# Reordering of the epilogue after the last attention step across the tensor, scalar, vector and GpSimd queues, with the semaphore waits adjusted to match

A Trainium2 kernel in raw Bass, reviewed for correctness before it was run.

## The reference

~~~python
import numpy as np
import jax
import jax.numpy as jnp
def _softmax(x, axis=-1):
    return jax.nn.softmax(x, axis=axis)
def _gelu(x):
    return jax.nn.gelu(x, approximate=True)
def _silu(x):
    return jax.nn.silu(x)
def _sigmoid(x):
    return jax.nn.sigmoid(x)
def _layernorm(x, axis=-1, eps=1e-05):
    m = jnp.mean(x, axis=axis, keepdims=True)
    v = jnp.var(x, axis=axis, keepdims=True)
    return (x - m) / jnp.sqrt(v + eps)
def _scatter_add(tgt, idx, src, axis=0):
    return tgt.at[idx].add(src)
def _segment_sum(src, seg, n):
    return jax.ops.segment_sum(src, seg, n)
kernel_name = 'mk_adaln_d1_jaxref_r8_1dbc68'
def setup_inputs(seed: int=0):
    np.random.seed(seed)
    _w = jnp.asarray
    def _L0_attn_setup():
        import jax, jax.numpy as jnp
        import numpy as np
        D_MODEL = 128
        NUM_HEADS = 16
        HEAD_DIM = D_MODEL // NUM_HEADS
        WINDOW_SIZE = 64
        SCALE = float(np.sqrt(HEAD_DIM))
        key = jax.random.key(seed)
        k1, k2, k3 = jax.random.split(key, 3)
        B, S = (4, 256)
        x = jax.random.normal(k1, (B, S, D_MODEL), dtype=jnp.float32)
        W_qkv = jax.random.normal(k2, (3 * D_MODEL, D_MODEL), dtype=jnp.float32) * (1.0 / np.sqrt(D_MODEL))
        W_o = jax.random.normal(k3, (D_MODEL, D_MODEL), dtype=jnp.float32) * (1.0 / np.sqrt(D_MODEL))
        return {'x': x, 'W_qkv': W_qkv, 'W_o': W_o}
    _L0_attn_in = _L0_attn_setup()
    def _L0_ffn_setup():
        import jax, jax.numpy as jnp
        import numpy as np
        H = 128
        I = 64
        E = 8
        TOPK = 2
        NGROUP = 4
        TOPKG = 2
        SCALE = 1.0
        B, S = (4, 128)
        def _gate(xf, gate_weight, bias):
            T = xf.shape[0]
            logits = xf @ gate_weight.T
            scores = jax.nn.sigmoid(logits)
            scores_for_choice = scores + bias[None, :]
            gsz = E // NGROUP
            grp = scores_for_choice.reshape(T, NGROUP, gsz)
            group_scores = jax.lax.top_k(grp, 2)[0].sum(-1)
            _, group_idx = jax.lax.top_k(group_scores, TOPKG)
            rows = jnp.arange(T)[:, None]
            group_mask = jnp.zeros((T, NGROUP), xf.dtype).at[rows, group_idx].set(1.0)
            score_mask = jnp.broadcast_to(group_mask[:, :, None], (T, NGROUP, gsz)).reshape(T, E)
            tmp_scores = jnp.where(score_mask > 0, scores_for_choice, 0.0)
            _, topk_idx = jax.lax.top_k(tmp_scores, TOPK)
            topk_weight = jnp.take_along_axis(scores, topk_idx, axis=1)
            if TOPK > 1:
                topk_weight = topk_weight / (topk_weight.sum(-1, keepdims=True) + 1e-20)
            topk_weight = topk_weight * SCALE
            return (topk_idx, topk_weight)
        key = jax.random.key(seed)
        k0, k1, k2, k3, k4 = jax.random.split(key, 5)
        return {'hidden_states': jax.random.normal(k0, (B, S, H), jnp.float32), 'gate_weight': jax.random.normal(k1, (E, H), jnp.float32) * (1.0 / np.sqrt(H)), 'e_score_correction_bias': jnp.zeros((E,), jnp.float32), 'gate_proj': jax.random.normal(k2, (E, I, H), jnp.float32) * 0.02, 'up_proj': jax.random.normal(k3, (E, I, H), jnp.float32) * 0.02, 'down_proj': jax.random.normal(k4, (E, H, I), jnp.float32) * 0.02}
    _L0_ffn_in = _L0_ffn_setup()
    _L0_c = _w((lambda *s: np.random.randn(*s).astype(np.float32) * 0.05)(8, 128))
    _L0_wmod = _w((lambda *s: np.random.randn(*s).astype(np.float32) * 0.05)(128, 6 * 128) * 128 ** (-0.5))
    _d = {'L0_attn_x': _L0_attn_in['x'], 'L0_attn_W_qkv': _L0_attn_in['W_qkv'], 'L0_attn_W_o': _L0_attn_in['W_o'], 'L0_ffn_gate_weight': _L0_ffn_in['gate_weight'], 'L0_ffn_e_score_correction_bias': _L0_ffn_in['e_score_correction_bias'], 'L0_ffn_gate_proj': _L0_ffn_in['gate_proj'], 'L0_ffn_up_proj': _L0_ffn_in['up_proj'], 'L0_ffn_down_proj': _L0_ffn_in['down_proj'], 'L0_c': _L0_c, 'L0_wmod': _L0_wmod}
    _x0 = _d['L0_attn_x']
    _d['L0_attn_x'] = jax.random.normal(jax.random.fold_in(jax.random.key(seed), 1), (8, 256, 128), dtype=_x0.dtype)
    del _x0
    return _d
def reference(L0_attn_x, L0_attn_W_qkv, L0_attn_W_o, L0_ffn_gate_weight, L0_ffn_e_score_correction_bias, L0_ffn_gate_proj, L0_ffn_up_proj, L0_ffn_down_proj, L0_c, L0_wmod):
    def _L0_attn_ref(x, W_qkv, W_o):
        import jax, jax.numpy as jnp
        import numpy as np
        D_MODEL = 128
        NUM_HEADS = 16
        HEAD_DIM = D_MODEL // NUM_HEADS
        WINDOW_SIZE = 64
        SCALE = float(np.sqrt(HEAD_DIM))
        B, S, _ = x.shape
        qkv = jnp.einsum('bsd,ed->bse', x, W_qkv)
        qkv = qkv.reshape(B, S, 3, NUM_HEADS, HEAD_DIM)
        qkv = jnp.transpose(qkv, (2, 0, 3, 1, 4))
        Q, K, V = (qkv[0], qkv[1], qkv[2])
        idx = jnp.arange(S)
        half = WINDOW_SIZE // 2
        mask = jnp.abs(idx[:, None] - idx[None, :]) <= half
        scores = jnp.einsum('bhqd,bhkd->bhqk', Q, K) / SCALE
        scores = jnp.where(mask[None, None], scores, -jnp.inf)
        attn = jax.nn.softmax(scores, axis=-1)
        out = jnp.einsum('bhqk,bhkd->bhqd', attn, V)
        out = jnp.transpose(out, (0, 2, 1, 3)).reshape(B, S, D_MODEL)
        return jnp.einsum('bsd,ed->bse', out, W_o)
    def _L0_ffn_ref(hidden_states, gate_weight, e_score_correction_bias, gate_proj, up_proj, down_proj):
        import jax, jax.numpy as jnp
        import numpy as np
        H = 128
        I = 64
        E = 8
        TOPK = 2
        NGROUP = 4
        TOPKG = 2
        SCALE = 1.0
        B, S = (4, 128)
        def _gate(xf, gate_weight, bias):
            T = xf.shape[0]
            logits = xf @ gate_weight.T
            scores = jax.nn.sigmoid(logits)
            scores_for_choice = scores + bias[None, :]
            gsz = E // NGROUP
            grp = scores_for_choice.reshape(T, NGROUP, gsz)
            group_scores = jax.lax.top_k(grp, 2)[0].sum(-1)
            _, group_idx = jax.lax.top_k(group_scores, TOPKG)
            rows = jnp.arange(T)[:, None]
            group_mask = jnp.zeros((T, NGROUP), xf.dtype).at[rows, group_idx].set(1.0)
            score_mask = jnp.broadcast_to(group_mask[:, :, None], (T, NGROUP, gsz)).reshape(T, E)
            tmp_scores = jnp.where(score_mask > 0, scores_for_choice, 0.0)
            _, topk_idx = jax.lax.top_k(tmp_scores, TOPK)
            topk_weight = jnp.take_along_axis(scores, topk_idx, axis=1)
            if TOPK > 1:
                topk_weight = topk_weight / (topk_weight.sum(-1, keepdims=True) + 1e-20)
            topk_weight = topk_weight * SCALE
            return (topk_idx, topk_weight)
        Bv, Sv, Hv = hidden_states.shape
        xf = hidden_states.reshape(-1, Hv).astype(jnp.float32)
        topk_idx, topk_weight = _gate(xf, gate_weight.astype(jnp.float32), e_score_correction_bias.astype(jnp.float32))
        y = jnp.zeros_like(xf)
        for e in range(E):
            combine_w = jnp.where(topk_idx == e, topk_weight, 0.0).sum(-1)
            g = xf @ gate_proj[e].T
            u = xf @ up_proj[e].T
            o = jax.nn.silu(g) * u @ down_proj[e].T
            y = y + combine_w[:, None] * o
        return y.reshape(Bv, Sv, Hv)
    x = L0_attn_x
    mod = (_silu(L0_c) @ L0_wmod).reshape(L0_c.shape[0], 6, 1, -1)
    sa, ca, ga, sb, cb, gb = (mod[:, 0], mod[:, 1], mod[:, 2], mod[:, 3], mod[:, 4], mod[:, 5])
    ga = (2 * (ga >= 0) - 1) * jnp.maximum(jnp.abs(ga), 0.25)
    gb = (2 * (gb >= 0) - 1) * jnp.maximum(jnp.abs(gb), 0.25)
    h = _layernorm(x, axis=-1) * (1 + ca) + sa
    x = x + ga * _L0_attn_ref(h, L0_attn_W_qkv, L0_attn_W_o)
    h = _layernorm(x, axis=-1) * (1 + cb) + sb
    x = x + gb * _L0_ffn_ref(h, L0_ffn_gate_weight, L0_ffn_e_score_correction_bias, L0_ffn_gate_proj, L0_ffn_up_proj, L0_ffn_down_proj)
    return x
_drawn_inputs = setup_inputs
def setup_inputs(seed=0):
    import zlib
    import numpy as np
    out = dict(_drawn_inputs(seed))
    spreads = {'L0_ffn_e_score_correction_bias': (0.0, 0.8)}
    factors = {'L0_ffn_gate_weight': 8.0,
     'L0_ffn_gate_proj': 8.0,
     'L0_ffn_up_proj': 8.0,
     'L0_ffn_down_proj': 8.0}
    for name, (base, spread) in spreads.items():
        noise = np.random.default_rng([zlib.crc32(name.encode()), seed]).standard_normal(out[name].shape)
        drawn = base * np.exp(spread * noise) if base else spread * noise
        out[name] = jnp.asarray(drawn.astype(out[name].dtype))
    for name, factor in factors.items():
        out[name] = (out[name] * factor).astype(out[name].dtype)
    return out
~~~

## The kernel before

This version passed the check below.

Parts that the change does not touch are left out, as marked.

~~~python
from contextlib import ExitStack
import numpy as np
import concourse.bass as bass
from concourse import mybir
ALU = mybir.AluOpType
ACT = mybir.ActivationFunctionType
AX = mybir.AxisListType
F32 = mybir.dt.float32
F32R = mybir.dt.float32r
BF16 = mybir.dt.bfloat16
B, S, D = 8, 256, 128
H, DH = 16, 8
HALF = 32
KB = 32
NKB = S // KB
WIN = KB + 2 * HALF
G = D // KB
NHG = H // G
BANKKB = 4
SC = BANKKB * WIN
VW = G * DH + G
OP = 64
XBUF = 4
E, I = 8, 64
NT = S // 128
EI = E * I
NC_ = EI // 128
NG, GSZ = 4, 2
TOPK = TOPKG = 2
EPS = 1e-5
GATE_MIN = 0.25
MASKED = -1e30
BANK = 512
GROUP_STEPS = 4 + 4
ROUTE = GROUP_STEPS + 1 + 4 + 4
MODS = 6
SA, CA, GA, SB, CB, GB = range(MODS)
C_ID = 0
C_MASK = C_ID + 128
C_NI = C_MASK + 2 * KB
C_ONES = C_NI + KB
C_DEN = C_ONES + 128
C_HEAD = C_DEN + G
C_LG = C_HEAD + G
C_LE = C_LG + NG * NG
C_END = C_LE + E * E
# ... lines 47 to 63 left out
def program(nc, x, wq, wk, wv, wo, gate_w, bias, w_gu, w_down, c_t, wmod, consts, out):
    with ExitStack() as ctx:
        def sb(name, shape, dt=F32):
            return ctx.enter_context(nc.sbuf_tensor(name, shape, dt))
        def sem(name):
            return ctx.enter_context(nc.semaphore(name))
# ... lines 70 to 120 left out
        ps = ctx.enter_context(nc.psum_tensor("ps", [128, 8, BANK], F32))
# ... lines 122 to 140 left out
        rden_ready, on_ready, x1_ready, ln2_stat, ln2_var, xn2_ready = (
            sem("rden_ready"), sem("on_ready"), sem("x1_ready"), sem("ln2_stat"), sem("ln2_var"), sem("xn2_ready"))
        route_step, cw_ready, gate_a_ready, act_ready, yg_ready = (
            sem("route_step"), sem("cw_ready"), sem("gate_a_ready"), sem("act_ready"), sem("yg_ready"))
        h_ready, q_ready, k_ready, probs_ready, o_ready, ont_ready = (
            sem("h_ready"), sem("q_ready"), sem("k_ready"), sem("probs_ready"), sem("o_ready"), sem("ont_ready"))
# ... lines 147 to 164 left out
        def down_bank(b, t):
            return W1 if b < B - 1 else (OB, W2)[t]
        def value_block(source, g):
            dst = v_bd[g * KB:(g + 1) * KB, source:source + 1, 0:1, g * DH:g * DH + 1]
# ... lines 169 to 203 left out
        def _(pool):
# ... lines 205 to 216 left out
            def weigh_experts(b, t):
                wait(pool, cw_ready, b, 1, 1)
                wait(pool, act_ready, b, NT, t + 1)
                wait(pool, actt_ps, b, NT, 0)
                nc.gpsimd.tensor_tensor(
# ... lines 222 to 226 left out
            def low_part(i):
                wait(pool, h2_hi_ready, i, 1, 1)
                wait(pool, up_ps, i, NT, 0)
                nc.gpsimd.tensor_tensor(h2_lo[:], h2_t[:], h2_hi[:].bitcast(F32), ALU.subtract)\
                  .then_inc(h2_lo_ready, 1)
            def add_output(b):
                wait(pool, yg_ready, b, 1, 1)
                wait(pool, out_stored, b, 16, 0)
                nc.gpsimd.tensor_tensor(out_sb[:], y_g[:], x1[:, b % 2], ALU.add).then_inc(out_ready, 1)
            def step(i, pre, att, tail, ffn):
                if tail:
                    scale_wo(i - 1)
                if ffn:
                    weigh_experts(i - 2, 0)
                    weigh_experts(i - 2, 1)
                if tail:
                    scale_x1(i - 1)
                if pre and i > 0:
                    scale_x(i + 1)
                if tail:
                    low_part(i - 1)
                if ffn:
                    add_output(i - 2)
            nc.gpsimd.memset(minus_half[:], -0.5).then_inc(zeroed, 1)
            nc.gpsimd.memset(q_pad[:], 0.0).then_inc(zeroed, 1)
            nc.gpsimd.memset(v_bd[:], 0.0).then_inc(zeroed, 1)
            nc.gpsimd.memset(o_t[:], 0.0).then_inc(zeroed, 1)
            pool.wait_ge(zeroed, 4)
            scale_x(0)
            scale_x(1)
            pool.wait_ge(w_loaded, 5 * 16)
            nc.gpsimd.tensor_copy(w_hi[:], wgu_sb[:]).then_inc(w_parts, 1)
            pool.wait_ge(w_parts, 1)
            nc.gpsimd.tensor_tensor(w_lo[:], wgu_sb[:], w_hi[:].bitcast(F32), ALU.subtract).then_inc(w_parts, 1)
            steps(step)
            scale_wo(B - 1)
            weigh_experts(B - 2, 0)
            scale_x1(B - 1)
            weigh_experts(B - 2, 1)
            low_part(B - 1)
            add_output(B - 2)
            weigh_experts(B - 1, 0)
            weigh_experts(B - 1, 1)
        @block.scalar
        def _(act_e):
            def modulate_x(b):
                wait(act_e, xt_ps, b, 1, 1)
                wait(act_e, v_ps, b, 1, 0)
                nc.scalar.activation(h_t[:], ps[:, W0, 0:S], ACT.Identity, scale=mod[:, CA, b:b + 1],
                                     bias=mod[:, SA, b:b + 1]).then_inc(h_ready, 1)
            def keep_q(b):
                wait(act_e, qk_ps, b, 1, 1)
                wait(act_e, scores_ps, b, NHG, 0)
                for hg in range(NHG):
                    rows = slice(G * DH * hg, G * DH * (hg + 1))
                    last = nc.scalar.activation(q_pad[rows, hg, HALF:HALF + S], ps[rows, W0, 0:S], ACT.Copy)
                last.then_inc(q_ready, 1)
            def keep_v(b):
                wait(act_e, v_ps, b, 1, 1)
                wait(act_e, pv_ps, b, NHG, 0)
                for source in range(BANKKB):
                    for g in range(G):
                        dst, src = value_block(source, g)
                        last = nc.scalar.activation(dst, src, ACT.Copy)
                last.then_inc(v_ready, 1)
            def modulate_x1(i):
                wait(act_e, h2t_ps, i, 1, 1)
                wait(act_e, up_ps, i, NT, 0)
                nc.scalar.activation(h2_t[:], ps[:, W2, 0:S], ACT.Identity, scale=mod[:, CB, i:i + 1],
                                     bias=mod[:, SB, i:i + 1]).then_inc(h2_ready, 1)
                wait(act_e, h2_ready, i, 1, 1)
                nc.scalar.activation(h2_hi[:], h2_t[:], ACT.Copy).then_inc(h2_hi_ready, 1)
                wait(act_e, logits_ps, i, 1, 1)
                wait(act_e, route_step, i, ROUTE, 0)
                nc.scalar.activation(ex[:].rearrange("p t e -> p (t e)"), ps[:, W2, 0:NT * E], ACT.Exp,
                                     scale=-1.0).then_inc(ex_ready, 1)
            def keep_gates(part):
                wait(act_e, gate_ps, part, 1, 1)
                nc.scalar.activation(gate_row[:, 2 * part:2 * part + 2].rearrange("p b w d -> p (b w d)"),
                                     ps[:, W2 if part == 1 else W1, :], ACT.Copy).then_inc(gate_row_ready, 1)
            def keep_on(i):
                wait(act_e, ont_ps, i, 1, 1)
                nc.scalar.activation(on_t[:], ps[:, W2, 0:S], ACT.Copy).then_inc(ont_ready, 1)
            def exponentials(i, hg):
                wait(act_e, shifted_ps, i, NHG, hg + 1)
                wait(act_e, pv_ps, i, NHG, hg - 1)
                half = hg % 2
                nc.scalar.activation(probs[:, half, :].rearrange("p (b c) -> p b c", b=2),
                                     ps[:, 2 * half:2 * half + 2, 0:SC], ACT.Exp,
                                     scale=float(DH) ** -0.5).then_inc(probs_ready, 1)
            def keep_o(i):
                wait(act_e, pv_ps, i, NHG, NHG)
                wait(act_e, ot_ps, i, 1, 0)
                for p0 in (0, OP):
                    nc.scalar.activation(o_t[p0:p0 + VW].rearrange("p a q -> p (a q)"), ps[p0:p0 + VW, OB, :],
                                         ACT.Copy).then_inc(o_ready, 1)
            def tanh_gate(b, t):
                wait(act_e, up_ps, b, NT, t + 1)
                wait(act_e, gate_a_ready, b, NT, t)
                nc.scalar.activation(tanh_g[:], ps[:, up_banks(b, t)[0], :], ACT.Tanh, scale=0.5).then_inc(tanh_ready, 1)
            def keep_act_t(b, t):
                wait(act_e, actt_ps, b, NT, t + 1)
                nc.scalar.activation(act_t[:, t].rearrange("p c n -> p (c n)"), ps[:, W0 + t, :],
                                     ACT.Copy).then_inc(actt_ready, 1)
            def step(i, pre, att, tail, ffn):
                if tail:
                    keep_o(i - 1)
                if ffn:
                    tanh_gate(i - 2, 0)
                if att:
                    exponentials(i, 0)
                if tail:
                    keep_on(i - 1)
                if i < 2:
                    keep_gates(2 * i)
                if ffn:
                    tanh_gate(i - 2, 1)
                if att:
                    exponentials(i, 1)
                if i < 2:
                    keep_gates(2 * i + 1)
                if ffn:
                    keep_act_t(i - 2, 0)
                    keep_act_t(i - 2, 1)
                if tail:
                    modulate_x1(i - 1)
                if att:
                    exponentials(i, 2)
                if pre:
                    modulate_x(i + 1)
                if att:
                    exponentials(i, 3)
                if pre:
                    keep_q(i + 1)
                    keep_v(i + 1)
            act_e.dma_start(ct_sb[:], c_t).then_inc(c_loaded, 16)
            nc.scalar.preload_act_table(ACT.Exp)
            act_e.wait_ge(c_loaded, 16)
            nc.scalar.activation(ct_t[:], ct_sb[:], ACT.Tanh, scale=0.5).then_inc(tanh_c_ready, 1)
            act_e.wait_ge(mod1_ready, 2)
            modulate_x(0)
            act_e.wait_ge(zeroed, 4)
            keep_q(0)
            keep_v(0)
            steps(step)
            tanh_gate(B - 2, 0)
            keep_o(B - 1)
            keep_on(B - 1)
            tanh_gate(B - 2, 1)
            keep_act_t(B - 2, 0)
            keep_act_t(B - 2, 1)
            modulate_x1(B - 1)
            tanh_gate(B - 1, 0)
            tanh_gate(B - 1, 1)
            keep_act_t(B - 1, 0)
            keep_act_t(B - 1, 1)
        @block.tensor
        def _(pe):
            def transpose_norm(b, bank, xn, ready, done):
                wait(pe, ready, b, NT, NT)
                for t in range(NT):
                    last = nc.tensor.transpose(ps[:, bank, t * 128:(t + 1) * 128], xn[:, t, :], ident)
                last.then_inc(done, 1)
            def transpose_x(b):
                wait(pe, actt_ready, b - 3, NT, 1)
                transpose_norm(b, W0, xn1, xn1_ready, xt_ps)
            def project_qk(b):
                wait(pe, h_ready, b, 1, 1)
                nc.tensor.matmul(ps[:, W0, 0:S], wq_sb[:], h_t[:], start=True, stop=True)
                if b in (1, 2):
                    pe.wait_ge(gate_row_ready, 2 * b)
                wait(pe, yg_ready, b - 3, 1, 1)
                nc.tensor.matmul(ps[:, W1, 0:S], wk_sb[:], h_t[:], start=True, stop=True).then_inc(qk_ps, 1)
            def project_v(b):
                wait(pe, h_ready, b, 1, 1)
                if b == 1:
                    pe.wait_ge(gate_row_ready, 2)
                wait(pe, ex_ready, b - 2, 1, 1)
                for t in range(NT):
                    last = nc.tensor.matmul(ps[:, W2, t * D:(t + 1) * D], h_t[:, t * 128:(t + 1) * 128],
                                            wv_sb[:], start=True, stop=True)
                last.then_inc(v_ps, 1)
            def scores(i, hg):
                half = hg % 2
                if hg == 0:
                    wait(pe, k_ready, i, 1, 1)
                    wait(pe, q_ready, i, 1, 1)
                wait(pe, probs_ready, i, NHG, hg - 1)
                for kb in range(NKB):
                    bank, j = 2 * half + kb // BANKKB, kb % BANKKB
# ... lines 417 to 430 left out
                    last = nc.tensor.matmul(
                        ps[:, 2 * half + j, 0:SC], quad_ones[:],
                        view(shift[:, half, j * BANKKB * KB:j * BANKKB * KB + 1], [[KB, BANKKB], [1, WIN]]),
                        start=False, stop=True, skip_group_check=True)
                last.then_inc(shifted_ps, 1)
            def weigh_values(i, hg):
                half = hg % 2
                wait(pe, probs_ready, i, NHG, hg + 1)
                if hg == 0:
                    wait(pe, v_ready, i, 1, 1)
                if hg == 0:
                    wait(pe, o_ready, i - 1, 2, 2)
                p0, c0 = OP * (hg % 2), S * (hg // 2)
                for kb in range(NKB):
                    lo, hi = max(0, (kb - 1) * KB), min(S, (kb + 2) * KB)
                    at = kb * WIN + lo - (kb - 1) * KB
                    last = nc.tensor.matmul(ps[p0:p0 + VW, OB, c0 + lo:c0 + hi],
                                            v_bd[:, kb, hg, :], probs[:, half, at:at + hi - lo],
                                            start=(hg < 2 and kb == 0), stop=(kb == NKB - 1),
                                            skip_group_check=True)
                last.then_inc(pv_ps, 1)
            def logits(b):
                if b == 0:
                    pe.wait_ge(w_loaded, 5 * 16)
                wait(pe, h2_ready, b, 1, 1)
                for t in range(NT):
                    last = nc.tensor.matmul(ps[:, W2, t * E:(t + 1) * E], h2_t[:, t * 128:(t + 1) * 128],
                                            gw_sb[:], start=True, stop=True)
                last.then_inc(logits_ps, 1)
            def up(b, t):
                if t == 0:
                    if b + 2 < B:
                        wait(pe, k_ready, b + 2, 1, 1)
                        wait(pe, q_ready, b + 2, 1, 1)
                    if b == 0:
                        pe.wait_ge(w_parts, 2)
                    wait(pe, h2_hi_ready, b, 1, 1)
                    wait(pe, h2_lo_ready, b, 1, 1)
                    wait(pe, yg_ready, b - 1, 1, 1)
                    if b == B - 1:
                        wait(pe, probs_ready, b, NHG, NHG)
                elif b < B - 2:
                    wait(pe, act_ready, b, NT, t)
                elif b == B - 2:
                    wait(pe, probs_ready, B - 1, NHG, 3)
                else:
                    wait(pe, act_ready, B - 2, NT, NT)
                tok = slice(t * 128, (t + 1) * 128)
                for w in range(2):
                    bank = up_banks(b, t)[w]
                    nc.tensor.matmul(ps[:, bank, :], h2_hi[:, tok], w_hi[:, w], start=True, stop=False)
                    nc.tensor.matmul(ps[:, bank, :], h2_hi[:, tok], w_lo[:, w], start=False, stop=False)
                    last = nc.tensor.matmul(ps[:, bank, :], h2_lo[:, tok], w_hi[:, w], start=False, stop=True)
                last.then_inc(up_ps, 1)
            def transpose_act(b, t):
                wait(pe, actw_ready, b, NT, t + 1)
                if b < B - 1:
                    wait(pe, act_ready, b, NT, NT if b < B - 2 else 1)
                elif t == 0:
                    wait(pe, yg_ready, b - 1, 1, 1)
                for c in range(NC_):
                    last = nc.tensor.transpose(ps[:, W0 + t, c * 128:(c + 1) * 128],
                                               act_w[:, t, c * 128:(c + 1) * 128], ident)
                last.then_inc(actt_ps, 1)
            def down(b, t):
                wait(pe, actt_ready, b, NT, NT if b < B - 1 else t + 1)
                for c in range(NC_):
                    last = nc.tensor.matmul(ps[:, down_bank(b, t), t * D:(t + 1) * D], act_t[:, t, c, :],
                                            wd_sb[:, c, :], start=(c == 0), stop=(c == NC_ - 1))
                last.then_inc(down_ps, 1)
            def transpose_o(i):
                wait(pe, o_ready, i, 2, 2)
                if i + 1 < B:
                    wait(pe, v_ready, i + 1, 1, 1)
                for t in range(NT):
                    for pair in range(2):
                        at = (t * 2 + pair) * 128
                        last = nc.tensor.transpose(ps[:, W2, at:at + OP + VW], o_t[:, pair, t * 128:(t + 1) * 128],
                                                   con[0:OP + VW, C_ID:C_ID + OP + VW])
                last.then_inc(ot_ps, 1)
            def transpose_on(i):
                wait(pe, on_ready, i, 1, 1)
                for t in range(NT):
                    last = nc.tensor.transpose(ps[:, W2, t * 128:(t + 1) * 128], o_n[:, t, :], ident)
                last.then_inc(ont_ps, 1)
            def output_projection(i):
                wait(pe, ont_ready, i, 1, 1)
                wait(pe, wog_ready, i, 1, 1)
                for t in range(NT):
                    last = nc.tensor.matmul(ps[:, W2, t * D:(t + 1) * D], on_t[:, t * 128:(t + 1) * 128],
                                            wo_g[:], start=True, stop=True)
                last.then_inc(wo_ps, 1)
            def transpose_x1(i):
                wait(pe, x1_ready, i, 1, 1)
                transpose_norm(i, W2, xn2, xn2_ready, h2t_ps)
            def modulation(js, bank):
                for j in js:
# ... lines 528 to 530 left out
            def gates_part(part):
# ... lines 532 to 538 left out
                for n in range(4):
                    last = nc.tensor.matmul(ps[:, W2 if part == 1 else W1, n * D:(n + 1) * D],
                                            view(gates[:, n % 2, 2 * part + n // 2:2 * part + n // 2 + 1], [[0, 128]]),
                                            ident, start=True, stop=True)
                last.then_inc(gate_ps, 1)
            def step(i, pre, att, tail, ffn):
# ... lines 545 to 568 left out
                    transpose_act(i - 2, 0)
                    transpose_act(i - 2, 1)
                weigh_values(i, 1)
                if tail:
                    transpose_x1(i - 1)
                scores(i, 3)
                if tail:
                    logits(i - 1)
                subtract_max(i, 2)
                if ffn:
                    down(i - 2, 0)
                    down(i - 2, 1)
                if pre:
                    transpose_x(i + 1)
                weigh_values(i, 2)
                subtract_max(i, 3)
                if pre:
                    project_qk(i + 1)
                    project_v(i + 1)
                else:
                    up(i - 1, 0)
                weigh_values(i, 3)
            pe.wait_ge(silu_step, 2)
            pe.wait_ge(mod1_loaded, 16)
            modulation((SA, CA), W1)
            pe.wait_ge(consts_loaded, 16)
            transpose_x(0)
            pe.wait_ge(qkv_loaded, 3 * 16)
            project_qk(0)
            project_v(0)
            pe.wait_ge(consts_made, 5)
            pe.wait_ge(dens_made, 1)
            steps(step)
            transpose_o(B - 1)
            up(B - 2, 1)
            transpose_on(B - 1)
            transpose_act(B - 2, 0)
            output_projection(B - 1)
            transpose_act(B - 2, 1)
            transpose_x1(B - 1)
            down(B - 2, 0)
            logits(B - 1)
            down(B - 2, 1)
            up(B - 1, 0)
            up(B - 1, 1)
            for t in range(NT):
                transpose_act(B - 1, t)
            for t in range(NT):
                down(B - 1, t)
        @block.vector
        def _(dve):
            def norm_stats(b, xs, stats, stat, mv, var):
                for t in range(NT):
                    nc.vector.bn_stats(stats[:, t, :], xs[:, t, :]).then_inc(stat, 1)
                wait(dve, stat, b, NT, NT)
                for t in range(NT):
                    nc.vector.bn_aggr(mv[:, t, :], stats[:, t, :]).then_inc(var, 1)
            def normalise(b, xs, mv, rs, rs_ready, xn, ready):
                wait(dve, rs_ready, b, 1, 1)
                for t in range(NT):
                    nc.vector.tensor_scalar(xn[:, t, :], xs[:, t, :], mv[:, t, 0:1], rs[:, t:t + 1],
                                            ALU.subtract, ALU.mult).then_inc(ready, 1)
            def norm1(b):
                wait(dve, x_loaded[b % XBUF], b // XBUF, 16, 16)
                norm_stats(b, x_sb[:, b % XBUF], stats1, ln1_stat, mv1, ln1_var)
            def norm1_apply(b):
                wait(dve, xt_ps, b, 1, 0)
                normalise(b, x_sb[:, b % XBUF], mv1, rstd1, rstd1_ready, xn1, xn1_ready)
            def keep_k(b):
                wait(dve, qk_ps, b, 1, 1)
                wait(dve, scores_ps, b, NHG, 0)
                nc.vector.tensor_tensor(k_bd[:], view(ps[:, W1, 0:1], [[KB, NKB], [0, G], [1, KB]]),
                                        view(con[:, C_HEAD:C_HEAD + 1], [[0, NKB], [1, G], [0, KB]]),
                                        ALU.mult).then_inc(k_ready, 1)
            def find_max(i, hg):
                half = hg % 2
                wait(dve, scores_ps, i, NHG, hg + 1)
                nc.vector.tensor_reduce(
                    blkmax[:, half, 1:1 + 3 * NKB],
                    view(ps[:, 2 * half, 0:1], [[BANK, 2], [KB, 3 * BANKKB], [1, KB]]),
                    AX.X, ALU.max, apply_transpose=True).then_inc(max_step, 1)
                wait(dve, max_step, i, 2 * NHG, 2 * hg + 1)
                nc.vector.tensor_reduce(row_max[:], view(blkmax[:, half, 0:1], [[3, NKB], [2, 3]]),
                                        AX.X, ALU.max).then_inc(max_step, 1)
# ... lines 653 to 658 left out
            def route_chain(b, start):
# ... lines 660 to 664 left out
                def before(dst_gt, dst_eq, dst_tie, dst_all, dst_rank, v, count, tie):
# ... lines 666 to 668 left out
                    then(nc.vector.tensor_tensor(dst_eq[:], other, mine, ALU.is_equal))
                    then(nc.vector.tensor_tensor(
                        dst_tie[:].rearrange("p t a b -> p t (a b)"), dst_eq[:].rearrange("p t a b -> p t (a b)"),
                        view(con[:, tie:tie + 1], [[0, NT], [1, count * count]]), ALU.mult))
                    dve.wait_ge(rank_gt, b * 2 + (1 if count == NG else 2))
                    then(nc.vector.tensor_tensor(dst_all[:], dst_gt[:], dst_tie[:], ALU.add))
                    then(nc.vector.tensor_reduce(dst_rank[:].rearrange("p t a -> p (t a)"),
                                                 dst_all[:].rearrange("p t a b -> p (t a) b"), AX.X, ALU.add))
                return n, then, before
            def route_groups(b):
                wait(dve, ex_ready, b, 1, 1)
                n, then, before = route_chain(b, 0)
                then(nc.vector.tensor_scalar(exp1[:], ex[:], 1.0, None, ALU.add))
                then(nc.vector.reciprocal(score[:], exp1[:]))
                then(nc.vector.tensor_tensor(choice[:], score[:], bias_sb[:], ALU.add))
                then(nc.vector.tensor_tensor(gsum[:], choice[:, :, 0::2], choice[:, :, 1::2], ALU.add))
                before(ggt, geq, gtie, gall, grank, gsum, NG, C_LG)
                assert n[0] == GROUP_STEPS
            def route_experts(b):
                wait(dve, actw_ready, b, NT, 0)
                n, then, before = route_chain(b, GROUP_STEPS)
                flat = "p t e -> p (t e)"
                then(nc.vector.scalar_tensor_tensor(
                    out=tmp[:].rearrange("p t (g e) -> p (t g) e", e=GSZ),
                    in0=view(grank[:], [[1, NT * NG], [0, GSZ]]), scalar=TOPKG - 0.5,
                    in1=choice[:].rearrange("p t (g e) -> p (t g) e", e=GSZ), op0=ALU.is_lt, op1=ALU.mult))
                before(egt, eeq, etie, eall, rank, tmp, E, C_LE)
                then(nc.vector.scalar_tensor_tensor(
                    out=wsel[:].rearrange(flat), in0=rank[:].rearrange(flat), scalar=TOPK - 0.5,
                    in1=score[:].rearrange(flat), op0=ALU.is_lt, op1=ALU.mult))
                then(nc.vector.tensor_reduce(wsum[:], wsel[:], AX.X, ALU.add))
                then(nc.vector.tensor_scalar(wsum2[:], wsum[:], 1e-20, 2.0, ALU.add, ALU.mult))
                then(nc.vector.reciprocal(rsum[:], wsum2[:]))
                nc.vector.tensor_tensor(cw[:], wsel[:], view(rsum[:], [[1, NT], [0, E]]), ALU.mult)\
                  .then_inc(cw_ready, 1)
                assert n[0] == ROUTE
            def activate(b, t):
                wait(dve, tanh_ready, b, NT, t + 1)
                nc.vector.scalar_tensor_tensor(out=gate_a[:], in0=tanh_g[:], scalar=1.0, in1=ps[:, up_banks(b, t)[0], :],
                                               op0=ALU.add, op1=ALU.mult).then_inc(gate_a_ready, 1)
                wait(dve, gate_a_ready, b, NT, t + 1)
                wait(dve, actw_ready, b, NT, 0)
                nc.vector.tensor_tensor(act[:, t, :], gate_a[:], ps[:, up_banks(b, t)[1], :], ALU.mult).then_inc(act_ready, 1)
            def normalise_o(i):
                wait(dve, ot_ps, i, 1, 1)
                nc.vector.reciprocal(
                    rden[:].rearrange("p t (a g) -> p (t a) g", g=G),
                    view(ps[:, W2, G * DH:G * DH + 1], [[OP, NT * NHG], [1, G]])).then_inc(rden_ready, 1)
                wait(dve, rden_ready, i, 1, 1)
                nc.vector.tensor_tensor(
                    o_n[:].rearrange("p t (a g d) -> p (t a) g d", a=NHG, g=G),
                    view(ps[:, W2, 0:1], [[OP, NT * NHG], [DH, G], [1, DH]]),
                    view(rden[:, 0, 0:1], [[G, NT * NHG], [1, G], [0, DH]]), ALU.mult).then_inc(on_ready, 1)
            def residual(i):
                wait(dve, wo_ps, i, 1, 1)
                wait(dve, out_ready, i - 2, 1, 1)
                nc.vector.tensor_tensor(x1[:, i % 2], ps[:, W2, 0:NT * D].rearrange("p (t d) -> p t d", t=NT),
                                        x_sb[:, i % XBUF], ALU.add).then_inc(x1_ready, 1)
                wait(dve, x1_ready, i, 1, 1)
                norm_stats(i, x1[:, i % 2], stats2, ln2_stat, mv2, ln2_var)
            def gate_output(b):
                wait(dve, down_ps, b, NT, NT)
                wait(dve, out_ready, b, 1, 0)
                nc.vector.tensor_tensor(
                    y_g[:], ps[:, W1, 0:NT * D].rearrange("p (t d) -> p t d", t=NT),
                    view(gate_row[:, b, 1, :], [[0, NT], [1, D]]), ALU.mult).then_inc(yg_ready, 1)
            def finish_output(t):
                b = B - 1
                wait(dve, down_ps, b, NT, t + 1)
                if t == 0:
                    wait(dve, out_ready, b, 1, 0)
                    wait(dve, out_stored, b, 16, 0)
                nc.vector.tensor_tensor(y_g[:, t], ps[:, down_bank(b, t), t * D:(t + 1) * D],
                                        gate_row[:, b, 1, :], ALU.mult).then_inc(yg_ready, 1)
                dve.wait_ge(yg_ready, B + t)
                nc.vector.tensor_tensor(out_sb[:, t], y_g[:, t], x1[:, b % 2, t], ALU.add).then_inc(out_ready, 1)
            def apply_norm2(i):
# ... lines 746 to 761 left out
            def step(i, pre, att, tail, ffn):
# ... lines 763 to 766 left out
                if ffn:
                    activate(i - 2, 0)
                if tail:
                    normalise_o(i - 1)
                if att:
                    find_max(i, 1)
                if ffn:
                    activate(i - 2, 1)
                if tail:
                    residual(i - 1)
# ... lines 777 to 788 left out
                if tail:
                    route_groups(i - 1)
                if ffn and not pre:
                    gate_output(i - 2)
                if pre:
                    keep_k(i + 1)
                if tail:
                    route_experts(i - 1)
            dve.memset(blkmax[:], -3e38).then_inc(consts_made, 1)
            dve.memset(shift[:].bitcast(F32), 0.0).then_inc(consts_made, 1)
            norm1(0)
            dve.wait_ge(tanh_c_ready, 1)
            nc.vector.scalar_tensor_tensor(out=silu2_c[:], in0=ct_t[:], scalar=1.0, in1=ct_sb[:],
                                           op0=ALU.add, op1=ALU.mult).then_inc(silu_step, 1)
            dve.wait_ge(silu_step, 1)
            nc.vector.tensor_scalar(silu_c[:], silu2_c[:], 0.5, None, ALU.mult).then_inc(silu_step, 1)
            norm1_apply(0)
            dve.wait_ge(mod_ps, 1)
            nc.vector.tensor_copy(mod[:, SA, :], ps[:, W1, SA * B:(SA + 1) * B]).then_inc(mod1_ready, 1)
            nc.vector.tensor_scalar(mod[:, CA, :], ps[:, W1, CA * B:(CA + 1) * B], 1.0, None, ALU.add)\
              .then_inc(mod1_ready, 1)
            dve.wait_ge(consts_loaded, 16)
            nc.vector.tensor_copy(ident_bf[:], ident).then_inc(consts_made, 1)
            nc.vector.tensor_copy(mask_bf[:].rearrange("p a q -> p (a q)"),
                                  con[:, C_MASK:C_MASK + 2 * KB]).then_inc(consts_made, 1)
            nc.vector.tensor_copy(quad_ones[:], con[:, C_ONES:C_ONES + 128]).then_inc(consts_made, 1)
            dve.wait_ge(zeroed, 4)
            nc.vector.tensor_copy(view(v_bd[:, 0, 0, G * DH:G * DH + 1], [[VW, NKB * NHG], [1, G]]),
                                  view(con[:, C_DEN:C_DEN + 1], [[0, NKB * NHG], [1, G]])).then_inc(dens_made, 1)
            keep_k(0)
            norm1(1)
            norm1_apply(1)
            steps(step)
            activate(B - 2, 0)
            normalise_o(B - 1)
            residual(B - 1)
            activate(B - 2, 1)
            apply_norm2(B - 1)
            gate_output(B - 2)
            route_groups(B - 1)
            activate(B - 1, 0)
            route_experts(B - 1)
            activate(B - 1, 1)
            for t in range(NT):
                finish_output(t)
def launch_inputs(a):
    t = np.ascontiguousarray
    wqkv = a["L0_attn_W_qkv"]
    up = lambda w: t(w.reshape(EI, D).T)
    return {
        "x": t(a["L0_attn_x"]),
        "wq": t(wqkv[0:D].T), "wk": t(wqkv[D:2 * D].T), "wv": t(wqkv[2 * D:3 * D].T),
        "wo": t(a["L0_attn_W_o"].T),
        "gate_w": t(a["L0_ffn_gate_weight"].T),
        "bias": t(np.broadcast_to(a["L0_ffn_e_score_correction_bias"], (128, NT, E))),
        "w_gu": t(np.stack([up(a["L0_ffn_gate_proj"]), up(a["L0_ffn_up_proj"])], axis=1)),
        "w_down": t(a["L0_ffn_down_proj"].transpose(0, 2, 1).reshape(NC_, 128, D).transpose(1, 0, 2)),
        "c_t": t(a["L0_c"].T), "wmod": t(a["L0_wmod"]),
        "consts": constants(),
    }
def kernel(**inputs):
    import concourse.bacc as bacc
    from concourse.bass_utils import run_bass_kernel_spmd
    nc = bacc.Bacc("TRN2", target_bir_lowering=False, num_devices=1)
    arrays = launch_inputs({k: np.asarray(v) for k, v in inputs.items()})
    aps = {k: nc.dram_tensor(k, v.shape, F32, kind="ExternalInput").ap() for k, v in arrays.items()}
    out = nc.dram_tensor("out", (B, S, D), F32, kind="ExternalOutput").ap()
    program(nc, out=out, **aps)
    return run_bass_kernel_spmd(nc, [arrays], core_ids=[0]).results[0]["out"]
~~~

## The change

After the last attention step, the serial path runs through the final batch's second norm, its routing and its expert layer. The change brings that path forward: batch B-1's norm transpose, modulation, logits and routing run before batch B-2's down projection, output gating and final add are finished. `modulate_x1` is split into `modulate_h2` and `route_input`, so that a copy of batch B-2 fits between the two. The waits follow the new order: the up projection of B-1 no longer waits for the gated output of B-2, the second activation transpose waits for it instead, and `activate` gains a wait that protects `gate_a`.

~~~diff
--- before.py
+++ after.py
@@ -263,11 +263,11 @@
             weigh_experts(B - 2, 0)
             scale_x1(B - 1)
             weigh_experts(B - 2, 1)
             low_part(B - 1)
-            add_output(B - 2)
             weigh_experts(B - 1, 0)
             weigh_experts(B - 1, 1)
+            add_output(B - 2)
         @block.scalar
         def _(act_e):
             def modulate_x(b):
                 wait(act_e, xt_ps, b, 1, 1)
@@ -288,15 +288,16 @@
                     for g in range(G):
                         dst, src = value_block(source, g)
                         last = nc.scalar.activation(dst, src, ACT.Copy)
                 last.then_inc(v_ready, 1)
-            def modulate_x1(i):
+            def modulate_h2(i):
                 wait(act_e, h2t_ps, i, 1, 1)
                 wait(act_e, up_ps, i, NT, 0)
                 nc.scalar.activation(h2_t[:], ps[:, W2, 0:S], ACT.Identity, scale=mod[:, CB, i:i + 1],
                                      bias=mod[:, SB, i:i + 1]).then_inc(h2_ready, 1)
                 wait(act_e, h2_ready, i, 1, 1)
                 nc.scalar.activation(h2_hi[:], h2_t[:], ACT.Copy).then_inc(h2_hi_ready, 1)
+            def route_input(i):
                 wait(act_e, logits_ps, i, 1, 1)
                 wait(act_e, route_step, i, ROUTE, 0)
                 nc.scalar.activation(ex[:].rearrange("p t e -> p (t e)"), ps[:, W2, 0:NT * E], ACT.Exp,
                                      scale=-1.0).then_inc(ex_ready, 1)
@@ -348,9 +349,10 @@
                 if ffn:
                     keep_act_t(i - 2, 0)
                     keep_act_t(i - 2, 1)
                 if tail:
-                    modulate_x1(i - 1)
+                    modulate_h2(i - 1)
+                    route_input(i - 1)
                 if att:
                     exponentials(i, 2)
                 if pre:
                     modulate_x(i + 1)
@@ -373,10 +375,11 @@
             keep_o(B - 1)
             keep_on(B - 1)
             tanh_gate(B - 2, 1)
             keep_act_t(B - 2, 0)
+            modulate_h2(B - 1)
             keep_act_t(B - 2, 1)
-            modulate_x1(B - 1)
+            route_input(B - 1)
             tanh_gate(B - 1, 0)
             tanh_gate(B - 1, 1)
             keep_act_t(B - 1, 0)
             keep_act_t(B - 1, 1)
@@ -465,10 +468,11 @@
                     if b == 0:
                         pe.wait_ge(w_parts, 2)
                     wait(pe, h2_hi_ready, b, 1, 1)
                     wait(pe, h2_lo_ready, b, 1, 1)
-                    wait(pe, yg_ready, b - 1, 1, 1)
-                    if b == B - 1:
+                    if b < B - 1:
+                        wait(pe, yg_ready, b - 1, 1, 1)
+                    else:
                         wait(pe, probs_ready, b, NHG, NHG)
                 elif b < B - 2:
                     wait(pe, act_ready, b, NT, t)
                 elif b == B - 2:
@@ -485,9 +489,9 @@
             def transpose_act(b, t):
                 wait(pe, actw_ready, b, NT, t + 1)
                 if b < B - 1:
                     wait(pe, act_ready, b, NT, NT if b < B - 2 else 1)
-                elif t == 0:
+                elif t == 1:
                     wait(pe, yg_ready, b - 1, 1, 1)
                 for c in range(NC_):
                     last = nc.tensor.transpose(ps[:, W0 + t, c * 128:(c + 1) * 128],
                                                act_w[:, t, c * 128:(c + 1) * 128], ident)
@@ -603,15 +607,15 @@
             up(B - 2, 1)
             transpose_on(B - 1)
             transpose_act(B - 2, 0)
             output_projection(B - 1)
+            transpose_x1(B - 1)
             transpose_act(B - 2, 1)
-            transpose_x1(B - 1)
+            logits(B - 1)
             down(B - 2, 0)
-            logits(B - 1)
-            down(B - 2, 1)
             up(B - 1, 0)
             up(B - 1, 1)
+            down(B - 2, 1)
             for t in range(NT):
                 transpose_act(B - 1, t)
             for t in range(NT):
                 down(B - 1, t)
@@ -703,8 +707,9 @@
                   .then_inc(cw_ready, 1)
                 assert n[0] == ROUTE
             def activate(b, t):
                 wait(dve, tanh_ready, b, NT, t + 1)
+                wait(dve, act_ready, b, NT, t)
                 nc.vector.scalar_tensor_tensor(out=gate_a[:], in0=tanh_g[:], scalar=1.0, in1=ps[:, up_banks(b, t)[0], :],
                                                op0=ALU.add, op1=ALU.mult).then_inc(gate_a_ready, 1)
                 wait(dve, gate_a_ready, b, NT, t + 1)
                 wait(dve, actw_ready, b, NT, 0)
@@ -823,13 +828,13 @@
             normalise_o(B - 1)
             residual(B - 1)
             activate(B - 2, 1)
             apply_norm2(B - 1)
+            route_groups(B - 1)
+            route_experts(B - 1)
+            activate(B - 1, 0)
+            activate(B - 1, 1)
             gate_output(B - 2)
-            route_groups(B - 1)
-            activate(B - 1, 0)
-            route_experts(B - 1)
-            activate(B - 1, 1)
             for t in range(NT):
                 finish_output(t)
 def launch_inputs(a):
     t = np.ascontiguousarray
~~~

## The check

The check is the build for the chip, then a run in the instruction-level simulator with its race detector on. The run must end, and the outputs must be finite and agree with the reference within bounds. The ways it can end:

A. it passes
B. a data race: two accesses to the same memory (SBUF, PSUM or DRAM) that nothing orders, a PSUM bank conflict among them
C. a semaphore race: a wait that different increments can meet, or an increment or clear that is not ordered with a wait and can change what the wait sees
D. deadlock or hang: instructions wait on each other for ever, whether the build finds the cycle, the simulator stops, or the run times out
E. NaN or inf turns up in an output or on the way
F. wrong values: finite, but they differ from the reference by more than the check allows
G. a read of memory that was never written or still holds another tile's data, or an access out of bounds
H. the build refuses the kernel: no space, an operand or instruction that the hardware rules do not allow, or a check of the builder such as low-precision accumulation
I. the chip stops the program with an error

## The review, before the run

B=8 and NT=2, so the tail handles batches 6 and 7. `up_banks` is not shown. Its waits imply banks W0/W1 for (6,0), 0/1 for (6,1), 2/3 for (7,0) and 0/1 for (7,1).

**Removed wait in `up(7,0)`.** This is the riskiest edit. The old `yg_ready` wait protected W1, which `gate_output(6)` reads. The remaining `wait(pe, probs_ready, b, NHG, NHG)` is what frees banks 2 and 3, so `up(7,0)` does not touch W1. `up(7,1)` takes banks 0/1 after `act_ready` reaches 14, when `activate(6,1)` has read both.

**W1.** The order of use is:
- `transpose_act(6,1)` writes it and `keep_act_t(6,1)` reads it.
- `down(6,0)` and `down(6,1)` write it, after `actt_ready` >= 14.
- `gate_output(6)` reads it after `down_ps` >= 14.
- `transpose_act(7,1)` writes it, now behind `elif t == 1:` with `yg_ready` >= 7.

Only `gate_output(6)` can supply the seventh increment. `finish_output` adds the eighth and ninth only after `down_ps` has passed 14, and PE reaches that after its own wait.

**W0.** `transpose_act(7,0)` lost its explicit wait. The last reader, `keep_act_t(6,0)`, is covered by PE's `actt_ready` >= 14 wait in `down(6,0)`, earlier in PE order.

**W2.** The chain is output projection, `residual(7)`, `transpose_x1(7)` (waits on `x1_ready` and `xn2_ready`), `modulate_h2(7)`, `logits(7)` (waits on `h2_ready`), `route_input(7)`, `down(7,1)`. The last link is ordered through `ex_ready`, `cw_ready`, `actw_ready`, and through ACT order before `actt_ready`. OB's last reader, `keep_o(7)`, precedes `transpose_o(7)`.

**SBUF reuse.**
- `gate_a`: the two `activate(7,·)` calls are now adjacent. `wait(dve, act_ready, b, NT, t)` asks for 14, then 15, each already produced by the preceding call.
- `tanh_g`: `tanh_gate` waits on `gate_a_ready` for the previous use.
- `act_t`: `down(6,1)` now comes after both up projections but still before `transpose_act(7,0)` in PE order. `keep_act_t(7,·)` waits on `actt_ps`, so it cannot overwrite early.
- `act` and `cw`: `activate(7,·)` and `route_experts(7)` wait for `actw_ready` >= 14.
- `act_w`: `weigh_experts(7,·)` waits for `actt_ps` >= 14.
- `h2_t`, `h2_hi`, `h2_lo`: writers wait for `up_ps` >= 14. `up(6,·)` followed `low_part(6)`, and `logits(6)` is earlier in PE order.
- `y_g`, `out_sb`: `finish_output(0)` waits for `out_ready` >= 7 and `out_stored` >= 112. `add_output(6)` reads `x1[:, 0]`, which nothing writes again.
- Routing scratch: `then` receives an instruction already emitted, so its wait must follow it. `route_experts` may directly follow `route_groups`; the counts stay 8 and 17.

**Deadlock.** The cross-engine order was followed to the end.
- `transpose_x1(7)` needs `apply_norm2(7)`, which needs `activate(6,1)`. That needs `up(6,1)` and `tanh_gate(6,1)`, both earlier.
- `modulate_h2(7)` needs only that transpose, and precedes `keep_act_t(6,1)`, whose transpose comes next on PE.
- `route_input(7)` needs `logits(7)`, which needs only `h2_ready`.
- `up(7,0)` needs `low_part(7)`, which sits behind `weigh_experts(6,1)`. That needs `act_ready` 14.
- `weigh_experts(7,·)` no longer sits behind `add_output(6)`, which would otherwise hold Pool until the later `gate_output(6)`. The two moves agree.
- `gate_output(6)` needs `down(6,1)`, which PE issues before its `yg_ready` wait. `finish_output(0)` needs `add_output(6)`, whose inputs are then complete.

No cycle appears.

**Build and numerics.** Both callers of the renamed function are updated. Arithmetic, shapes, dtypes and start flags do not change. In W1 the `down(6,0)` group is closed before `down(6,1)` starts, and the clear touches bits, not data.

**Least trusted place:** the removed `yg_ready` wait in `up(7,0)`, because it rests on the inferred `up_banks`. The explicit `probs_ready` wait makes banks 2/3 the consistent reading.

Chances: A 90%, B 4%, C 1%, D 2%, E 0.5%, F 1%, G 0.5%, H 0.5%, I 0.5%.

Forecast: A.

## The result

The version passed the check.

## An earlier try

An earlier version of this change failed with a data race:

~~~text
RaceCondition: Single-core race (core 0)
WRITE(gate_a) without proper synchronization with prior op READ(gate_a) which is DVE instruction #437, but this WRITE is only synchronized with DVE instructions through #436.
Prior Instruction I-3091 : DVE TensorTensor wait:S[actw_ready]>=14 out=[dt.float32@act_set:[[1024, 128], [1, 512]]] in=[dt.float32@gate_a_set:[[512, 128], [1, 512]], dt.float32@ps_set+1536:[[4096, 128], [1, 512]]] op=AluOpType.mult  update:S[act_ready]++1
Current Instruction I-3093 : DVE TensorScalarPtr wait:S[tanh_ready]>=16 out=[dt.float32@gate_a_set:[[512, 128], [1, 512]]] in=[dt.float32@tanh_g_set:[[512, 128], [1, 512]], 1, dt.float32@ps_set:[[4096, 128], [1, 512]]] op0=AluOpType.add reverse0=False op1=AluOpType.mult reverse1=False apply_transpose=False is_tensor_scalar_addr=False is_scalar_tensor_tensor=True is_tensor_tensor_scan=False negate_second_output=False  update:S[gate_a_ready]++1
~~~

From that version to this one:

~~~diff
--- before.py
+++ after.py
@@ -258,21 +258,21 @@
             nc.gpsimd.tensor_copy(w_hi[:], wgu_sb[:]).then_inc(w_parts, 1)
             pool.wait_ge(w_parts, 1)
             nc.gpsimd.tensor_tensor(w_lo[:], wgu_sb[:], w_hi[:].bitcast(F32), ALU.subtract).then_inc(w_parts, 1)
             steps(step)
             scale_wo(B - 1)
             weigh_experts(B - 2, 0)
             scale_x1(B - 1)
             weigh_experts(B - 2, 1)
             low_part(B - 1)
-            add_output(B - 2)
             weigh_experts(B - 1, 0)
             weigh_experts(B - 1, 1)
+            add_output(B - 2)
         @block.scalar
         def _(act_e):
             def modulate_x(b):
                 wait(act_e, xt_ps, b, 1, 1)
                 wait(act_e, v_ps, b, 1, 0)
                 nc.scalar.activation(h_t[:], ps[:, W0, 0:S], ACT.Identity, scale=mod[:, CA, b:b + 1],
                                      bias=mod[:, SA, b:b + 1]).then_inc(h_ready, 1)
             def keep_q(b):
                 wait(act_e, qk_ps, b, 1, 1)
@@ -607,20 +607,20 @@
             up(B - 2, 1)
             transpose_on(B - 1)
             transpose_act(B - 2, 0)
             output_projection(B - 1)
             transpose_x1(B - 1)
             transpose_act(B - 2, 1)
             logits(B - 1)
             down(B - 2, 0)
             up(B - 1, 0)
+            up(B - 1, 1)
             down(B - 2, 1)
-            up(B - 1, 1)
             for t in range(NT):
                 transpose_act(B - 1, t)
             for t in range(NT):
                 down(B - 1, t)
         @block.vector
         def _(dve):
             def norm_stats(b, xs, stats, stat, mv, var):
                 for t in range(NT):
                     nc.vector.bn_stats(stats[:, t, :], xs[:, t, :]).then_inc(stat, 1)
@@ -702,18 +702,19 @@
                     in1=score[:].rearrange(flat), op0=ALU.is_lt, op1=ALU.mult))
                 then(nc.vector.tensor_reduce(wsum[:], wsel[:], AX.X, ALU.add))
                 then(nc.vector.tensor_scalar(wsum2[:], wsum[:], 1e-20, 2.0, ALU.add, ALU.mult))
                 then(nc.vector.reciprocal(rsum[:], wsum2[:]))
                 nc.vector.tensor_tensor(cw[:], wsel[:], view(rsum[:], [[1, NT], [0, E]]), ALU.mult)\
                   .then_inc(cw_ready, 1)
                 assert n[0] == ROUTE
             def activate(b, t):
                 wait(dve, tanh_ready, b, NT, t + 1)
+                wait(dve, act_ready, b, NT, t)
                 nc.vector.scalar_tensor_tensor(out=gate_a[:], in0=tanh_g[:], scalar=1.0, in1=ps[:, up_banks(b, t)[0], :],
                                                op0=ALU.add, op1=ALU.mult).then_inc(gate_a_ready, 1)
                 wait(dve, gate_a_ready, b, NT, t + 1)
                 wait(dve, actw_ready, b, NT, 0)
                 nc.vector.tensor_tensor(act[:, t, :], gate_a[:], ps[:, up_banks(b, t)[1], :], ALU.mult).then_inc(act_ready, 1)
             def normalise_o(i):
                 wait(dve, ot_ps, i, 1, 1)
                 nc.vector.reciprocal(
                     rden[:].rearrange("p t (a g) -> p (t a) g", g=G),
@@ -824,21 +825,21 @@
             norm1_apply(1)
             steps(step)
             activate(B - 2, 0)
             normalise_o(B - 1)
             residual(B - 1)
             activate(B - 2, 1)
             apply_norm2(B - 1)
             route_groups(B - 1)
             route_experts(B - 1)
-            gate_output(B - 2)
             activate(B - 1, 0)
             activate(B - 1, 1)
+            gate_output(B - 2)
             for t in range(NT):
                 finish_output(t)
 def launch_inputs(a):
     t = np.ascontiguousarray
     wqkv = a["L0_attn_W_qkv"]
     up = lambda w: t(w.reshape(EI, D).T)
     return {
         "x": t(a["L0_attn_x"]),
         "wq": t(wqkv[0:D].T), "wk": t(wqkv[D:2 * D].T), "wv": t(wqkv[2 * D:3 * D].T),
~~~

## Which parts matter

Each of these was run through the same check:

- the change without its part at lines 267 to 270 (from `add_output(B - 2)`) of the kernel before: passed the check
- the change without its part at lines 469 to 470 (from `wait(pe, yg_ready, b - 1, 1, 1)`) of the kernel before: deadlocked ("DeadlockException: Deadlock detected! / simulate(): machine quiescent with 5 timeline(s) still parked — deadlock: /   core 0 I-2149: parked on SemWait { wait: SyncWait { sync_type: semaphore, id: 152, ant_name: Some("yg_ready"), wait_mode: sem_ge_imm, wait_value: Some(7), wait_reg: None }, receive_overhead_ns: 12 }")
- the change without its part at lines 707 to 831 (from `nc.vector.scalar_tensor_tensor(out=gate_a[:], in0=tanh_g[:], scalar=1.`) of the kernel before: passed the check

## Why

The tool texts fix how the waits count. `wait(engine, sem, b, per, n)` asks for b·per+n: `tanh_ready` >= 16 is 7·2+2, and `yg_ready` 7 is 6·1+1.

**`gate_a` between the two last activations.** DVE now runs `activate(B - 1, 0)` and `activate(B - 1, 1)` back to back.
- The first call writes `gate_a`, then reads it in the multiply into `act`. The second call overwrites it.
- `tanh_ready` >= 16 does not cover that read. `tanh_gate(7, 1)` waits for `gate_a_ready` >= 15, which the write of `gate_a` raises, not the multiply.
- `wait(dve, act_ready, b, NT, t)` asks for 7·2+1 = 15, and the multiply itself raises that count.

The earlier try had the two calls adjacent without this line. It failed with "WRITE(gate_a) without proper synchronization with prior op READ(gate_a)". The write waited for `tanh_ready`>=16, so it belongs to `activate(7, 1)`. The synchronised range ended at #436, one instruction short of the multiply, #437.

With the whole 707–831 part dropped, both the wait and the new DVE order go, and the version passes. In that order `route_experts(B - 1)` stands between the two calls, and its chain of waits on DVE's own later results appears to give the cover. So the wait is the price of adjacency. The final order without only this wait was not run.

**The wait taken out of `up(7, 0)`.** On PE the order is `down(B - 2, 0)`, `up(B - 1, 0)`, `up(B - 1, 1)`, `down(B - 2, 1)`. On DVE `gate_output(B - 2)` comes after both last activations.
- With the old line kept, `up(7, 0)` would wait for `yg_ready` >= 7, which only `gate_output(6)` supplies.
- `gate_output(6)` needs `down_ps` >= 14, hence `down(6, 1)`, which lies behind `up(7, 0)` on PE.
- It also stands behind `activate(7, 0)`, which needs the result of `up(7, 0)`.

The run without this part deadlocked, parked on `yg_ready` with wait_value Some(7). In the code shown, three waits would ask for 7 there. Pool's `add_output(6)` sits behind `weigh_experts(7, 0)`, which needs `act_ready` 15, and PE's `transpose_act(7, 1)` comes later. By elimination the parked wait is the one in `up(7, 0)`.

With the wait out the race detector reports nothing: the full version passes with it on. The earlier error text points to the reason: `activate(7, 0)` reads `ps_set+1536`, which is bank 3 at 512 elements a bank, and `activate(7, 1)` reads bank 0. In the waits shown, these score banks are freed by `probs_ready` and `act_ready`, not by `yg_ready`.

**W1 before the last transpose.** `gate_output(6)` reads W1. `elif t == 1:` puts the `yg_ready` >= 7 wait on `transpose_act(7, 1)`, which writes bank `W0 + t`. PE issues `down(6, 1)` before this wait, so the count can arrive. Dropping the wait should race with that read, and moving `down(6, 1)` behind the transposes should deadlock. Neither was run.

**W0.** `transpose_act(7, 0)` keeps no wait of its own on the old contents. `down(6, 0)`, earlier on PE, waits for `actt_ready` >= 14, which comes after ACT has read both transposed halves.

**Pool order.** Dropping the move of `add_output(B - 2)` also passes. In that order `gate_output(6)` needs nothing from `weigh_experts(7, ·)`, so Pool is delayed, not stuck.

**Not settled.** The split into `modulate_h2` and `route_input`, the moved W1 wait and the reordered PE queue were not each run apart. `up_banks` and the bank constants are in left-out lines, and only two bank numbers show in the tool text. No run shows a time, so the gain is open.

## On a chip

The pass does not show that the chip's activation results match the simulator's, and here Exp feeds the expert comparisons, where a near tie could go the other way. Nothing shown is a chip run or a timing, so whether the new order is faster is open too.

## The review in hindsight

The forecast was right. Two steps carried it.

The first was the count on `gate_a`: "asks for 14, then 15, each already produced by the preceding call". That is the hazard on which the earlier try failed, and the review tied it to the two calls being adjacent.

The second was the removed wait in `up(7, 0)`, which it named as least trusted. From the other waits it inferred banks 2/3 for the first half and 0/1 for the second. The earlier error text agrees as far as it goes: bank 3 for the second operand of `activate(7, 0)`, bank 0 for the first of `activate(7, 1)`.

It examined that removal only for the race it might open. It did not say that the new PE order makes the removal necessary. `down(6, 1)` now stands behind `up(7, 0)`, so the old wait could never be met, as the run without the part shows. That is an omission, not an error.

Its remark that `add_output(6)` "would otherwise hold Pool" fits the run in which that move was dropped and the check still passed: Pool waits longer but does not hang.

## What to carry to other kernels

When two calls that share a scratch buffer become neighbours on one engine's queue, look for a wait that covers the last reader, on its own semaphore, on that of a later compute instruction of the engine or through other engines, or for an explicit drain. A semaphore raised by the buffer's writer does not cover the read that follows, and work that used to stand between the calls may have given the cover unseen.
When instructions are moved past a wait, check that every instruction on the waiting engine's own queue that the supplier of its count depends on, directly or through other engines, still comes before the wait. A wait that was only a safeguard in the old order can be a deadlock in the new one.
